# A change to a kernel

A Trainium2 kernel in raw Bass. Each change is traced through the code before it is run; then its result is given, and at the end why.

## The inputs

The reference program's inputs, by name, type and shape:

~~~text
x: float32 [384, 1024]
src: int32 [6528]
dst: int32 [6528]
edge_type_5: int32 [6528]
L0_gnn_edge_type_weights: float32 [4]
L0_gnn_wq: float32 [1024, 1024]
L0_gnn_bq: float32 [1024]
L0_gnn_wk: float32 [1024, 1024]
L0_gnn_bk: float32 [1024]
L0_gnn_wv: float32 [1024, 1024]
L0_gnn_bv: float32 [1024]
L0_gnn_wiq: float32 [1024, 1024]
L0_gnn_biq: float32 [1024]
L0_gnn_wik: float32 [1024, 1024]
L0_gnn_bik: float32 [1024]
L0_gnn_wiv: float32 [1024, 1024]
L0_gnn_biv: float32 [1024]
L0_gnn_wo: float32 [1024, 1024]
L0_gnn_bo: float32 [1024]
L0_ffn_clip_x: float32 [1]
L0_ffn_clip_down: float32 [1]
L0_ffn_w_gate: float32 [352, 1024]
L0_ffn_w_up: float32 [352, 1024]
L0_ffn_w_down: float32 [1024, 352]
~~~

## The kernel

This version passes the check below. Parts that the changes do not touch are left out, as marked.

~~~python
from contextlib import ExitStack
import concourse.bass as bass
from concourse import mybir
F32 = mybir.dt.float32
F32R = mybir.dt.float32r
BF16 = mybir.dt.bfloat16
F16 = mybir.dt.float16
I32 = mybir.dt.int32
ALU = mybir.AluOpType
ACT = mybir.ActivationFunctionType
X_AXIS = mybir.AxisListType.X
AXES = (X_AXIS, mybir.AxisListType.XY)
P = 128
N = 384
NT = N // P
C = 1024
KT = C // P
PAIRS = 8
D = 64
HC = C // 2
E = 6528
EPS = 7
EC = 8 * EPS
ONE_HOT = (7, 6)
I_F = 352
I_TILES = [(0, P), (P, P), (2 * P, I_F - 2 * P)]
IT = len(I_TILES)
RING = 4
STAGE = 2
CV, CIV, CQ, CK, CPAIR, CO = 0, 8, 16, 24, 32, 48
CHUNKS = 56
AHEAD = 2
MAGIC = 1.5 * 2.0 ** 23
NO_EDGE = -1e30
QMAX = 127.0
LN_EPS = 1e-5
SCALE = 1.0 / D ** 0.5
BIAS_V, BIAS_Q, BIAS_K, BIAS_IQ, BIAS_IK, BIAS_IV = (KT * i for i in range(6))
CODE_LOW = -108
def gnn_ffn(nc, x, weights, biases, bias_o, edge_cols, edge_rows, edge_w, clips,
            w_gate_up, w_down, key_rows, down_scale_row, out):
    with ExitStack() as ctx:
        def sb(name, shape, dt):
            return ctx.enter_context(nc.sbuf_tensor(name, shape, dt))
        def sem(name):
            return ctx.enter_context(nc.semaphore(name))
        X = sb("X", [P, NT, C], F32)
        XT = [sb(f"XT{i}", [P, KT, N], F32R) for i in range(2)]
        AT = [sb(f"AT{i}", [P, KT, N], F32R) for i in range(2)]
        QT = [sb(f"QT{i}", [P, KT, N], F32R) for i in range(2)]
# ... lines 51 to 54 left out
        PT = [[sb(f"PT{h}{i}", [P, NT, N], F32R) for i in range(2)] for h in range(2)]
        QP = [sb(f"QP{h}", [P, N], F32R) for h in range(2)]
        KH = [sb(f"KH{h}", [P, N], F32R) for h in range(2)]
        KL = [sb(f"KL{h}", [P, N], F32R) for h in range(2)]
        ROWS = [slice(h * D, h * D + D) for h in range(2)]
        VP = [sb(f"VP{i}", [P, NT, P], F32R) for i in range(2)]
        guT = sb("guT", [P, KT, 2 * I_F], BF16)
        wdT = sb("wdT", [P, IT, C], BF16)
        ident = sb("ident", [P, P], F32)
        wide = sb("wide", [P, 5 * P], BF16)
        tri = sb("tri", [P, P], BF16)
        iota = sb("iota", [P, N], F16)
# ... lines 67 to 87 left out
        PS = ctx.enter_context(nc.psum_tensor("PS", [P, 8, HC], F32))
        PROJ, TPOSE, SCORE, OUT = 0, 2, 4, 6
        ACC = 4
# ... lines 91 to 98 left out
        SM = [scratch[:, h * NT * N:(h + 1) * NT * N].rearrange("p (t n) -> p t n", t=NT) for h in range(2)]
# ... lines 100 to 112 left out
        WO, GATE, UP, DOWN, RED = (0, 4, 6), (0, 1, 2), (3, 6, 7), (0, 1, 2, 3, 6, 7), ((2, 3), (4, 5))
        def wo_chunk(c):
            if c < RING:
                return [ring[i][:, c, :] for i in range(2)]
            area, at_c = (QT, (c - RING) * C) if c < 7 else (AT, 0)
            return [area[i][:, :, :].rearrange("p k n -> p (k n)")[:, at_c:at_c + C] for i in range(2)]
        def xq_ps(b):
            return PS[:, 4 + b, :].bitcast(BF16)[:, 0:2 * N].rearrange("p (k n) -> p k n", k=2)
# ... lines 121 to 130 left out
        dve_chain = sem("dve_chain")
# ... lines 132 to 172 left out
        red_b = sem("red_b")
# ... lines 174 to 192 left out
            def __init__(self, eng, s):
                self.eng, self.sem, self.n = eng, s, 0
            def link(self, ins):
                ins.then_inc(self.sem, 1)
                self.n = self.n + 1
            def join(self):
                self.eng.wait_ge(self.sem, self.n)
            def step(self, ins):
                self.link(ins)
                self.join()
        block = ctx.enter_context(nc.Block())
        @block.sync
        def _(sp):
            def load(c, slot):
                sp.dma_start(stage[:, slot, :], weights[bass.ds(c, 1), :, :].rearrange("c p n -> p (c n)")
                             ).then_inc(stage_in[slot], 16)
            def load_ffn(i, j):
                slot = j % 2
                sp.wait_ge(ffn_q, 4 * i + (j + 1))
                buf = 2 if (i, j) == (0, 1) else slot
                if j < IT:
                    sp.dma_start(gu_in[buf], w_gate_up[bass.ds(IT * i + j, 1), :, :].rearrange(
                        "s p (b n) -> p (s b) n", b=2)
                                 ).then_inc(ffn_in[slot], 16)
                sp.dma_start(dn_in[buf], w_down[bass.ds(4 * i + j, 1), :, :].rearrange("s p n -> p (s n)")
                             ).then_inc(ffn_in[slot], 16)
# ... lines 219 to 222 left out
            def chunks(first, last):
                with sp.Fori(first // 2, last // 2) as i:
                    for j in range(2):
                        sp.wait_ge(w_low, 2 * i + (j - 1))
                        load(2 * i + j, j)
# ... lines 228 to 231 left out
            def keys_and_chunks(first, last):
                with sp.Fori(first, last) as i:
                    for j in range(2):
                        sp.wait_ge(key_used, 2 * i + (j + 1))
                        sp.dma_start(key_bc[:, j, :, :], key_rows[bass.ds((2 * i + j) * EPS, EPS), :].unsqueeze(0)
                                     .to_broadcast([P, EPS, P])).then_inc(key_in[j], 16)
                        sp.wait_ge(w_low, 2 * i + (j + 3))
                        load(2 * i + (j + 4), j)
# ... lines 240 to 260 left out
            for m in range(NT):
                for hf in range(2):
                    cs = slice(hf * HC, (hf + 1) * HC)
                    sp.wait_ge(y_out[hf], m + 1)
                    sp.dma_start(out[m * P:(m + 1) * P, cs], X[:, m, cs]).then_inc(out_done, 16)
            sp.wait_ge(out_done, 16 * 2 * NT)
        @block.gpsimd
        def _(pool):
            pool.memset(ident[:, :], 0.0).then_inc(consts, 1)
            pool.memset(wide[:, :], 0.0).then_inc(consts, 1)
            pool.memset(tri[:, :], 1.0).then_inc(consts, 1)
            pool.memset(ones[:, :], 1.0).then_inc(consts, 1)
# ... lines 273 to 276 left out
            pool.affine_select(out=ident[:, :], in_=ident[:, :], compare_op=ALU.not_equal, fill=1.0,
                               base=0, pattern=[[-1, P]], channel_multiplier=1).then_inc(consts, 1)
            pool.affine_select(out=wide[:, 2 * P:3 * P], in_=wide[:, 2 * P:3 * P], compare_op=ALU.not_equal,
                               fill=1.0, base=0, pattern=[[-1, P]], channel_multiplier=1).then_inc(consts, 1)
            pool.affine_select(out=tri[:, :], in_=tri[:, :], compare_op=ALU.is_ge,
# ... lines 282 to 285 left out
            def low(c, slot):
                pool.wait_ge(w_high, c + 1)
                pool.tensor_tensor(ring[1][:, slot, :], stage[:, slot % STAGE, :],
                                   ring[0][:, slot, :].bitcast(F32), ALU.subtract).then_inc(w_low, 1)
            for c in range(CIV):
# ... lines 291 to 294 left out
                if c >= 2:
                    m, hf = (c - 2) // 2, c % 2
                    cs = slice(hf * HC, (hf + 1) * HC)
                    pool.tensor_tensor(X[:, m, cs], X[:, m, cs], bo_bc[:, cs], ALU.add).then_inc(bo_added, 1)
            with pool.Fori(0, 6) as i:
# ... lines 300 to 303 left out
            def spare_low(c):
                pool.wait_ge(w_high, c + 1)
                high, low_part = wo_chunk(c - CO)
                pool.tensor_tensor(low_part, stage[:, c % STAGE, :], high.bitcast(F32), ALU.subtract).then_inc(w_low, 1)
            def pair_v(u):
                pool.wait_ge(o_full, 2 * u + 1)
                pool.tensor_copy(VP[0][:, :, :], V2[:, :, bass.ds(u * P, P)]).then_inc(vp_high, 1)
                pool.wait_ge(vp_high, u + 1)
                pool.sem_inc(vp_seen, 1)
                pool.tensor_tensor(VP[1][:, :, :], V2[:, :, bass.ds(u * P, P)],
                                   VP[0][:, :, :].bitcast(F32), ALU.subtract).then_inc(vp_low, 1)
# ... lines 315 to 331 left out
        def _(act):
# ... lines 333 to 344 left out
            def high(c2, c, slot):
                act.wait_ge(stage_in[slot % STAGE], 16 * (c2 + 1))
                act.wait_ge(w_used, c + 1)
                act.activation(ring[0][:, slot, :], stage[:, slot % STAGE, :], ACT.Copy).then_inc(w_high, 1)
            def spare_high(c):
                act.wait_ge(stage_in[c % STAGE], 16 * (c // 2 + 1))
                act.wait_ge(w_used, RING + (CO if c == CHUNKS - 1 else CO - 1))
                act.activation(wo_chunk(c - CO)[0], stage[:, c % STAGE, :], ACT.Copy).then_inc(w_high, 1)
            def t_take(tau, bank, dst):
                act.wait_ge(t_full, tau + 1)
                act.activation(dst, PS[:, bank, 0:N], ACT.Copy).then_inc(t_high, 1)
# ... lines 356 to 362 left out
            def early(dst, chunk0, bias0):
                with act.Fori(0, 2) as i:
                    for j in range(4):
                        high(2 * i + ((chunk0 + AHEAD + j) // 2), 4 * i + (chunk0 + AHEAD + j), (j + AHEAD) % RING)
                        act.wait_ge(w_used, 4 * i + (RING + chunk0 + j + 1))
                        act.activation(dst[0][:, bass.ds(4 * i + j, 1), :].rearrange("p k n -> p (k n)"),
                                       PS[:, PROJ + j % 2, 0:N], ACT.Identity,
                                       bias=bias[:, bass.ds(4 * i + (bias0 + j), 1)]).then_inc(proj_high, 1)
# ... lines 371 to 394 left out
            def q_high(t):
                act.wait_ge(w_used, 2 * t + (RING + CPAIR + 1))
                for h, r in enumerate(ROWS):
                    ins = act.activation(QP[h][r, :], PS[r, PROJ, 0:N], ACT.Identity,
                                         bias=bias[r, bass.ds(t + BIAS_IQ, 1)])
                ins.then_inc(proj_high, 1)
            def k_high(t):
                act.wait_ge(w_used, 2 * t + (RING + CPAIR + 2))
                for h, r in enumerate(ROWS):
                    for to in (ROWS[1 - h], r):
                        ins = act.activation(KH[h][to, :], PS[r, PROJ + 1, 0:N], ACT.Identity,
                                             bias=bias[r, bass.ds(t + BIAS_IK, 1)])
                ins.then_inc(proj_high, 1)
            def exps(p, h):
                act.wait_ge(nb_ready, 2 * p + (h + 1))
                for m in range(NT):
                    ins = act.activation(SM[h][:, m, :], SM[h][:, m, :], ACT.Exp, scale=SCALE,
                                         bias=smx[:, 1, h * NT + m:h * NT + m + 1],
                                         accum_out=smx[:, 2, h * NT + m:h * NT + m + 1])
                ins.then_inc(exp_done, 1)
            def o_take(u, h):
                r = slice(h * D, h * D + D)
                act.wait_ge(o_full, 2 * u + (h + 2))
                act.activation(XT[0][r, bass.ds(u, 1), :].rearrange("p k n -> p (k n)"), PS[r, OUT + h, 0:N],
                               ACT.Identity, bias=bias[r, bass.ds(u + BIAS_IV, 1)]).then_inc(o_high, 1)
            def probs_high(u, first, last):
                for n in range(first, last):
                    t_take(6 * u + (8 + n), TPOSE + n % 2, PT[n // NT][0][:, n % NT, :])
# ... lines 423 to 432 left out
            def pair(u, half, c, slot):
                probs_high(u, 2, 4)
                k_high(u + 1)
                probs_high(u, 4, 6)
                high(half, c, slot)
                o_take(u, 0)
                high(half, c + 1, slot + 1)
                exps(u + 1, 0)
                q_high(u + 2)
                exps(u + 1, 1)
                probs_high(u + 1, 0, 2)
                o_take(u, 1)
# ... lines 445 to 462 left out
            o_take(7, 0)
            o_take(7, 1)
            chain.step(act.activation(rs[:, 4, :], kinds[:, 0:NT], ACT.Sqrt))
            for m in range(NT):
                act.wait_ge(var_ready, NT + m + 1)
                act.activation(rs[:, 1, m:m + 1], rs[:, 0, m:m + 1], ACT.Sqrt).then_inc(root_ready, 1)
                act.activation(V2[:, m, :], X[:, m, :], ACT.Identity, bias=nmean[:, m:m + 1]).then_inc(centred, 1)
            chain.step(act.activation(rs[:, 4, :], kinds[:, 0:NT], ACT.Sigmoid))
            act.wait_ge(centred, NT)
            act.wait_ge(x_scaled, 1)
            for hf in range(2):
                for m in range(NT):
                    half = V2[:, m, hf * HC:(hf + 1) * HC]
                    act.activation(half, half, ACT.Copy, scale=rs[:, 5, m:m + 1]).then_inc(t_ready, 1)
            for k in range(KT // 2):
                act.wait_ge(xqt_full, k + 1)
                act.activation(xqT[:, 2 * k:2 * k + 2, :], xq_ps(k % 2), ACT.Copy).then_inc(xqt_evac, 1)
            act.wait_ge(scales_ready, 1)
            for i, (_, iw) in enumerate(I_TILES):
                act.wait_ge(gu_full, i + 1)
                act.activation(sig[0:iw, i, :], PS[0:iw, GATE[i], 0:N], ACT.Sigmoid,
                               scale=wsc[0:iw, 2, i:i + 1]).then_inc(sig_ready, 1)
            act.wait_ge(h_scale, 1)
            for i, (_, iw) in enumerate(I_TILES):
                act.activation(hid[0:iw, i, :], hid[0:iw, i, :], ACT.Copy,
                               scale=gmx[0:iw, 12:13]).then_inc(ht_ready, 1)
            act.wait_ge(dsbc_in, 16)
            act.activation(ds_bc, ds_bc, ACT.Copy, scale=gmx[:, 10:11]).then_inc(ds_scaled, 1)
        @block.tensor
        def _(pe):
            pe.sem_inc(w_used, RING)
            pe.sem_inc(oh_used, EPS)
            pe.sem_inc(o_full, 1)
            pe.wait_ge(consts, 10)
            for m in range(NT):
                pe.wait_ge(y_ready, m + 1)
                for k in range(KT):
                    ins = pe.transpose(PS[:, k, m * P:(m + 1) * P], V2[:, m, k * P:(k + 1) * P], ident[:, :])
                    if m == NT - 1:
                        ins.then_inc(t_full, 1)
            def passes(outs, lhs, rhs, start, stop):
                for n, (a, b) in enumerate(((0, 0), (0, 1), (1, 0))):
                    ins = pe.matmul(outs, lhs[a], rhs[b], start=start and n == 0, stop=stop and n == 2,
                                    skip_group_check=True)
                return ins
            def begin(c, a):
                pe.wait_ge(w_low, c + 1)
                if a is not None:
                    pe.wait_ge(proj_low, a + 1)
            def part(slot, bank, src, ks, after=None, turned=False):
                w = [ring[i][:, slot, :].rearrange("p (k o) -> p k o", k=KT) for i in range(2)]
                for k in ks:
                    if turned:
                        pe.wait_ge(t_low, k + 3)
                    ins = passes(PS[:, PROJ + bank, 0:N], [w[i][:, k, :] for i in range(2)],
                                 [src[i][:, k, :] for i in range(2)], k == 0, k == KT - 1)
                    if after and k < KT - 1:
                        after(k)
                return ins
            def finish(ins):
                ins.then_inc(w_used, 1)
            def project(c, a, slot, src):
                begin(c, a)
                finish(part(slot, slot % 2, src, range(KT)))
            with pe.Fori(0, 2) as i:
                for j in range(4):
                    begin(4 * i + j, 4 * i + j)
                    pe.wait_ge(t_low, j + 3)
                    finish(part(j, j % 2, XT, range(KT), turned=j == 0))
            def ffn_turn(i, j):
                pe.wait_ge(ffn_q, 4 * i + (j + 3))
                pe.wait_ge(ffn_evac, 4 * i + (j + 1))
                if j < IT:
                    iw = I_TILES[j][1]
                    for k in range(KT):
                        pe.transpose(gu_ps[:, k, 0:iw], gu_q[0:iw, k // 4, k % 4 * P:(k % 4 + 1) * P], wide[0:iw, 2 * P:2 * P + iw])
                for t, (i0, iw) in enumerate(I_TILES):
                    ins = pe.transpose(dn_ps[0:iw, t, :], dn_q[:, i0:i0 + iw], wide[:, 2 * P:3 * P])
                ins.then_inc(ffn_full, 1)
            with pe.Fori(0, 2) as i:
                for j in range(4):
                    pe.wait_ge(w_low, 4 * i + (CIV + j + 1))
                    pe.wait_ge(proj_low, 2 * j + 4)
                    w = [ring[s][:, j, :].rearrange("p (k o) -> p k o", k=2) for s in range(2)]
                    for k2 in range(2):
                        k = 2 * j + k2
                        for m in range(NT):
                            if k == 0:
                                pe.wait_ge(acc_free, NT * i + (m + 1))
                            ins = passes(PS[:, ACC + m, :], [AT[s][:, k, m * P:(m + 1) * P] for s in range(2)],
                                         [w[s][:, k2, :] for s in range(2)], k == 0, k == KT - 1)
                    ins.then_inc(w_used, 1)
                    ffn_turn(i, j)
            pe.wait_ge(acc_free, 3 * NT)
            pe.wait_ge(diag_ready, 1)
            for s in range(NT):
                pe.matmul(PS[:, ACC + s, 0:N], diag[:, :], wide[:, (2 - s) * P:(5 - s) * P], start=True, stop=False,
                          skip_group_check=True)
            def edge(e, slot):
                pe.wait_ge(oh_ready, e + 1)
                for s in range(NT):
                    ins = pe.matmul(PS[:, ACC + s, 0:N], onehot[:, slot, 0, s * P:(s + 1) * P],
                                    onehot[:, slot, 1, :], start=False, stop=False, skip_group_check=True)
                ins.then_inc(oh_used, 1)
            with pe.Fori(0, 2) as i:
                for j in range(4):
                    first = 2 * sum(ONE_HOT) * i + (sum(ONE_HOT) * (j // 2) + ONE_HOT[0] * (j % 2))
                    begin(4 * i + (CQ + j), 4 * i + (8 + j))
                    finish(part(j, j % 2, XT, range(KT), lambda k: edge(first + k, k) if k < ONE_HOT[j % 2] else None))
            for s in range(NT):
                ins = pe.matmul(PS[:, ACC + s, 0:N], wide[:, 0:P], wide[:, 0:N], start=False, stop=True,
                                skip_group_check=True)
            ins.then_inc(code_full, 1)
            with pe.Fori(0, 2) as i:
                for j in range(4):
                    project(4 * i + (CK + j), 4 * i + (16 + j), j, XT)
            pe.wait_ge(ffn_evac, 8 + 1)
            pe.transpose(PS[0:KT, TPOSE, 0:P], dsc[:, 1, :], ident[:, :]).then_inc(ds_turned, 1)
            def score(p, m):
                for h in range(2):
                    pe.wait_ge(s_free, 6 * p + (2 * m + h + 1))
                    for k in (KH, KL):
                        ins = pe.matmul(PS[:, SCORE + h, 0:N], QP[h][:, m * P:(m + 1) * P], k[h][:, :],
                                        start=k is KH, stop=k is KL)
                    ins.then_inc(s_full, 1)
            def turn_probs(u, h, m):
                if m == 0:
                    pe.wait_ge(p_ready, 2 * u + (h + 1))
                pe.wait_ge(t_low, 6 * u + (8 + 3 * h + m + 1))
                for n in range(NT):
                    ins = pe.transpose(PS[:, TPOSE + (h * NT + m) % 2, n * P:(n + 1) * P],
                                       SM[h][:, n, m * P:(m + 1) * P], ident[:, :])
                ins.then_inc(t_full, 1)
            def weigh(u, h):
                pe.wait_ge(vp_low, u + 1)
                pe.wait_ge(t_low, 6 * u + (8 + 3 * h + 3 + 2))
                pe.wait_ge(o_low, 2 * u + (h + 1))
                for m in range(NT):
                    ins = passes(PS[:, OUT + h, 0:N], [VP[s][:, m, :] for s in range(2)],
                                 [PT[h][s][:, m, :] for s in range(2)], m == 0, m == NT - 1)
                ins.then_inc(o_full, 1)
            project(32, 24, 0, QT)
            project(33, 25, 1, AT)
            begin(34, 26)
            part(2, 0, QT, range(0, 4))
            pe.wait_ge(proj_low, 26 + 2)
            score(0, 0)
            part(2, 0, QT, range(4, 6))
            score(0, 1)
            finish(part(2, 0, QT, range(6, 8)))
            score(0, 2)
            begin(35, 27)
            part(3, 1, AT, range(0, 6))
            turn_probs(0, 0, 0)
            turn_probs(0, 0, 1)
            finish(part(3, 1, AT, range(6, 8)))
            def pair(u, c0, slot0):
                a0 = 2 * u + 28
                begin(c0, a0)
                part(slot0, 0, QT, range(0, 4))
                turn_probs(u, 0, 2)
                turn_probs(u, 1, 0)
                part(slot0, 0, QT, range(4, 6))
                turn_probs(u, 1, 1)
                turn_probs(u, 1, 2)
                finish(part(slot0, 0, QT, range(6, 8)))
                weigh(u, 0)
                pe.wait_ge(proj_low, a0 + 2)
                score(u + 1, 0)
                begin(c0 + 1, a0 + 1)
                part(slot0 + 1, 1, AT, range(0, 1))
                score(u + 1, 1)
                part(slot0 + 1, 1, AT, range(1, 2))
                score(u + 1, 2)
                part(slot0 + 1, 1, AT, range(2, 6))
                weigh(u, 1)
                finish(part(slot0 + 1, 1, AT, range(6, 8)))
                turn_probs(u + 1, 0, 0)
                turn_probs(u + 1, 0, 1)
            with pe.Fori(0, 3) as i:
                for b in range(2):
                    pair(2 * i + b, 4 * i + (36 + 2 * b), 2 * b)
            def output(m, hf, j):
                w = [chunk[:, :].rearrange("p (k o) -> p k o", k=2) for chunk in wo_chunk(4 * hf + j)]
                if m == 0:
                    pe.wait_ge(w_low, CO + 4 * hf + j + 1)
                    pe.wait_ge(o_low, 4 * (j + 1) + 2)
                for k2 in range(2):
                    k = 2 * j + k2
                    ins = passes(PS[:, WO[m] + hf, :], [XT[i][:, k, m * P:(m + 1) * P] for i in range(2)],
                                 [w[i][:, k2, :] for i in range(2)], k == 0, k == KT - 1)
                if j == 3:
                    ins.then_inc(wo_full, 1)
            pe.wait_ge(proj_low, 39 + 2)
            output(0, 0, 0)
            turn_probs(6, 0, 2)
            turn_probs(6, 1, 0)
            output(0, 0, 1)
            turn_probs(6, 1, 1)
            turn_probs(6, 1, 2)
            pe.wait_ge(proj_low, 40 + 2)
            score(7, 0)
            score(7, 1)
            weigh(6, 0)
            score(7, 2)
            weigh(6, 1)
            output(0, 0, 2)
            turn_probs(7, 0, 0)
            turn_probs(7, 0, 1)
            output(0, 1, 0)
            turn_probs(7, 0, 2)
            turn_probs(7, 1, 0)
            output(0, 1, 1)
            turn_probs(7, 1, 1)
            turn_probs(7, 1, 2)
            weigh(7, 0)
            output(0, 1, 2)
            weigh(7, 1)
            for m in range(NT):
                for hf in range(2):
                    for j in range(3 if m == 0 else 0, 4):
                        output(m, hf, j)
            def reduce_max(n):
                row, all_rows = RED[n]
                for i in range(3):
                    pe.wait_ge(red_t, 3 * n + i + 1)
                    ins = pe.transpose(PS[0:1, row, i * P:(i + 1) * P], gmx[:, 4 * n + i:4 * n + i + 1], ident[:, :])
                ins.then_inc(red_b, 1)
                pe.wait_ge(red_m, n + 1)
                pe.matmul(PS[:, all_rows, 0:1], ones[:, :], gmx[0:1, 8:9], start=True, stop=True).then_inc(red_b, 1)
            reduce_max(0)
            def turn_ints(k):
                pe.wait_ge(xq_ready, k // 2 * NT + NT)
                if k >= 2:
                    pe.wait_ge(xqt_evac, k - 1)
                for k2 in range(2):
                    for m in range(NT):
                        cs = slice((k % 2 * 2 + k2) * P, (k % 2 * 2 + k2 + 1) * P)
                        ins = pe.transpose(xq_ps(k % 2)[:, k2, m * P:(m + 1) * P], xq[k // 2][:, m, cs],
                                           wide[:, 2 * P:3 * P])
                ins.then_inc(xqt_full, 1)
            for hf in range(2):
                turn_ints(2 * hf)
                turn_ints(2 * hf + 1)
                pe.wait_ge(xqt_evac, 2 * hf + 2)
                for g in range(2):
                    for i, (i0, iw) in enumerate(I_TILES):
                        for k in range(4 * hf, 4 * hf + 4):
                            ins = pe.matmul(PS[0:iw, (GATE, UP)[g][i], 0:N], guT[:, k, g * I_F + i0:g * I_F + i0 + iw],
                                            xqT[:, k, :], start=(k == 0), stop=(k == KT - 1), skip_group_check=True)
                        if hf == 1:
                            ins.then_inc(gu_full, 1)
            reduce_max(1)
            for t in range(2 * NT):
                m, hf = t // 2, t % 2
                for i, (_, iw) in enumerate(I_TILES):
                    if t == 0:
                        pe.wait_ge(hq_ready, i + 1)
                    ins = pe.matmul(PS[:, DOWN[t], :], hq[0:iw, i, m * P:(m + 1) * P],
                                    wdT[0:iw, i, hf * HC:(hf + 1) * HC], start=(i == 0), stop=(i == IT - 1))
                ins.then_inc(d_full, 1)
        @block.vector
        def _(dve):
            chain = Chain(dve, dve_chain)
            dve.sem_inc(t_low, 2)
            dve.sem_inc(proj_low, 2)
            dve.sem_inc(acc_free, NT)
            dve.sem_inc(key_used, 2)
            dve.sem_inc(ffn_q, 2)
            dve.sem_inc(ffn_evac, 1)
            dve.sem_inc(s_free, 2)
            dve.sem_inc(o_low, 2)
            def moments(m):
                for g in range(2):
                    chain.link(dve.bn_stats(stats[:, m, g, :], X[:, m, g * HC:(g + 1) * HC]))
                chain.join()
                chain.step(dve.bn_aggr(mv[:, m, :], stats[:, m, :, :].rearrange("p a b -> p (a b)")))
                dve.tensor_scalar(rs[:, 0, m:m + 1], mv[:, m, 1:2], LN_EPS, None, ALU.add).then_inc(var_ready, 1)
            def norm(n, m):
                v, root, inv, two = (rs[:, c, m:m + 1] for c in range(4))
                dve.wait_ge(root_ready, NT * n + m + 1)
                chain.step(dve.reciprocal(inv, root))
                chain.step(dve.scalar_tensor_tensor(two, inv, v, root, ALU.mult, ALU.add))
                chain.step(dve.tensor_scalar(two, two, 0.5, None, ALU.mult))
                chain.step(dve.reciprocal(inv, two))
                dve.tensor_scalar(V2[:, m, :], X[:, m, :], mv[:, m, 0:1], inv,
                                  ALU.subtract, ALU.mult).then_inc(y_ready, 1)
            for m in range(NT):
                dve.wait_ge(x_in[m], 16)
                moments(m)
                if m:
                    norm(0, m - 1)
            norm(0, NT - 1)
            dve.wait_ge(edges_in, 2 * 16)
            dve.scalar_tensor_tensor(key_row[:, :], edge_row[:, 0, :], float(N), edge_row[:, 1, :],
                                     ALU.mult, ALU.add).then_inc(keys_made, 1)
            def t_rest(tau, bank, high, low):
                dve.wait_ge(t_high, tau + 1)
                dve.tensor_tensor(low, PS[:, bank, 0:N], high.bitcast(F32), ALU.subtract).then_inc(t_low, 1)
            for k in range(KT):
                t_rest(k, k, XT[0][:, k, :], XT[1][:, k, :])
            SRC, DST, KEY, TYP, NEG, VAL = range(6)
            chain.link(dve.tensor_copy(ecol[:, SRC, :], edges[:, 0, :]))
            chain.link(dve.tensor_copy(ecol[:, DST, :], edges[:, 1, :]))
            chain.step(dve.tensor_scalar(ecol[:, TYP, :], edges[:, 2, :], 4.0, -1.0, ALU.min, ALU.add))
            chain.link(dve.scalar_tensor_tensor(ecol[:, KEY, :], ecol[:, SRC, :], float(N), ecol[:, DST, :],
                                                ALU.mult, ALU.add))
            chain.step(dve.tensor_scalar(ecol[:, NEG, :], ecol[:, TYP, :], 0.0, 4.0, ALU.is_lt, ALU.mult))
            chain.step(dve.tensor_tensor(ecol[:, TYP, :], ecol[:, TYP, :], ecol[:, NEG, :], ALU.add))
            chain.step(dve.tensor_scalar(ecol[:, TYP, :], ecol[:, TYP, :], 0.25, 1.0, ALU.mult, ALU.add))
            dve.wait_ge(consts, 10)
            chain.step(dve.tensor_scalar(code_e[:, :], code_e[:, :], 23, None, ALU.logical_shift_left))
            chain.link(dve.tensor_tensor(ecol[:, VAL, :], ecol[:, TYP, :], code_e[:, :].bitcast(F32), ALU.mult))
            chain.link(dve.tensor_copy(iota[:, :], iota_i))
            chain.link(dve.memset(gmx[:, 4:4 + IT], 0.0))
            dve.tensor_scalar(diag[:, :], ident[:, :], 1.75 * 2.0 ** (CODE_LOW - 4), None,
                              ALU.mult).then_inc(diag_ready, 1)
            for h in range(2):
                chain.link(dve.memset(KL[h][ROWS[1 - h], :].bitcast(F32), 0.0))
            def tile_low(a, k, b, dst, col):
                dve.wait_ge(proj_high, a + 1)
                at_k = [dst[s][:, bass.ds(k, 1), :].rearrange("p k n -> p (k n)") for s in range(2)]
                dve.scalar_tensor_tensor(at_k[1], PS[:, PROJ + b, 0:N], bias[:, bass.ds(col, 1)],
                                         at_k[0].bitcast(F32), ALU.add, ALU.subtract).then_inc(proj_low, 1)
            dve.wait_ge(small_in, 3 * 16)
            def to_ints(both, turned):
                for src, _, sc, col in both:
                    chain.link(dve.tensor_reduce(sc[:, 0, col], src, AXES[len(src.shape) - 2], ALU.max, apply_absolute_value=True))
                chain.join()
                for _, _, sc, col in both:
                    chain.link(dve.tensor_scalar(sc[:, 1, col], sc[:, 0, col], 1.0 / QMAX, None, ALU.mult))
                chain.join()
                for _, _, sc, col in both:
                    chain.link(dve.reciprocal(sc[:, 2, col], sc[:, 1, col]))
                chain.join()
                for src, _, sc, col in both:
                    chain.link(dve.tensor_scalar(src, src, sc[:, 2, col], MAGIC, ALU.mult, ALU.add))
                chain.join()
                dve.wait_ge(ffn_evac, turned)
                for src, q, _, _ in both:
                    ins = dve.tensor_scalar(q, src, MAGIC, None, ALU.subtract)
                ins.then_inc(ffn_q, 1)
            def later_edge(s, b, n):
                dve.wait_ge(key_in[b], n)
                cols = bass.ds(s * EPS, EPS) if not isinstance(s, int) else slice(s * EPS, (s + 1) * EPS)
                dve.wait_ge(key_used, s + 2)
                chain.step(dve.tensor_tensor(same[:, :, :], key_bc[:, b, :, :],
                                             ecol[:, KEY, cols].unsqueeze(2).to_broadcast([P, EPS, P]),
                                             ALU.is_equal))
                chain.step(dve.tensor_tensor(same[:, :, :], same[:, :, :],
                                             tri[:, :].unsqueeze(1).to_broadcast([P, EPS, P]), ALU.mult))
                dve.tensor_reduce(dup[:, cols], same[:, :, :], X_AXIS, ALU.max).then_inc(key_used, 1)
            def ffn_step(i, j):
                dve.wait_ge(ffn_in[j % 2], [64 * i + 32, 48 * i + 32, 64 * i + 64, 48 * i + 48][j])
                buf = 2 if (i, j) == (0, 1) else j % 2
                gu = [(gu_in[buf], gu_q, wsc, bass.ds(IT * i + j, 1))] if j < IT else []
                to_ints(gu + [(dn_in[buf], dn_q, dsc, bass.ds(4 * i + j, 1))], 4 * i + (j + 1))
            base = chain.n
            with dve.Fori(0, 3) as i:
                for b in range(2):
                    chain.n = 4 * i + (base + 2 * b)
                    tile_low(2 * i + b, 2 * i + b, b, AT, 2 * i + (BIAS_V + b))
                    later_edge(2 * i + b, b, 16 * i + 16)
            chain.n = base + 12
            tile_low(6, 6, 0, AT, BIAS_V + 6)
            later_edge(6, 0, 4 * 16)
            ffn_step(0, 0)
            tile_low(7, 7, 1, AT, BIAS_V + 7)
            ffn_step(0, 1)
            later_edge(7, 1, 4 * 16)
            dve.wait_ge(key_used, 8 + 2)
            chain.step(dve.tensor_scalar(dup[:, :], dup[:, :], -1.0, 1.0, ALU.mult, ALU.add))
            chain.step(dve.tensor_tensor(ecol[:, VAL, :], ecol[:, VAL, :], dup[:, :], ALU.mult))
            for s in range(2, 8):
                ffn_step(s // 4, s % 4)
            dve.wait_ge(ffn_full, 8)
            def one_hot(first, before, n):
                for s in range(n):
                    e = first + s
                    dve.wait_ge(oh_used, before + (min(s, ONE_HOT[1] - 1) + 1 + EPS))
                    dve.tensor_scalar(onehot[:, s, 0, :], iota[:, :], ecol[:, SRC, bass.ds(e, 1)],
                                      ecol[:, VAL, bass.ds(e, 1)], ALU.is_equal, ALU.mult)
                    dve.tensor_scalar(onehot[:, s, 1, :], iota[:, :], ecol[:, DST, bass.ds(e, 1)],
                                      None, ALU.is_equal).then_inc(oh_ready, 1)
            def q_tile(s, b):
                tile_low(s + 8, s, b, QT, s + BIAS_Q)
            ROUND = sum(ONE_HOT)
            one_hot(0, -EPS, ONE_HOT[0])
            with dve.Fori(0, 3) as i:
                one_hot(ROUND * i + ONE_HOT[0], ROUND * i, ONE_HOT[1])
                q_tile(2 * i, 0)
                one_hot(ROUND * i + ROUND, ROUND * i + ONE_HOT[0], ONE_HOT[0])
                q_tile(2 * i + 1, 1)
            one_hot(3 * ROUND + ONE_HOT[0], 3 * ROUND, ONE_HOT[1])
            q_tile(6, 0)
            q_tile(7, 1)
            dve.wait_ge(soft_in, 2)
            chain.step(dve.scalar_tensor_tensor(ew[:, 4, :], ew[:, 0, :], 0.0, ew[:, 3, :], ALU.max, ALU.add))
            chain.step(dve.tensor_scalar(ew[:, 5, :], ew[:, 4, :], 1.0 / SCALE, None, ALU.mult))
            chain.step(dve.tensor_scalar(clip[:, 2, :], clip[:, 1, :], 1.0, None, ALU.add))
            chain.step(dve.reciprocal(clip[:, 3, :], clip[:, 2, :]))
            chain.step(dve.tensor_scalar(clip[:, 2, :], clip[:, 3, :], 1.0 / QMAX, None, ALU.mult))
            code = PS[:, ACC:ACC + NT, 0:N]
            dve.wait_ge(code_full, 1)
            kind = SM[0].bitcast(I32)
            chain.step(dve.tensor_scalar(kind, code.bitcast(I32), 21, 3, ALU.logical_shift_right, ALU.bitwise_and))
            chain.step(dve.tensor_scalar(mask, code, 0.0, NO_EDGE, ALU.is_equal, ALU.mult))
            base = chain.n
            with dve.Fori(0, 4) as w:
                chain.n = 2 * w + base
                tile_low(2 * w + 16, 2 * w, 0, AT, 2 * w + BIAS_K)
                chain.step(dve.tensor_scalar(SM[1], kind, kinds[:, bass.ds(w, 1)], ew[:, 5, bass.ds(w, 1)],
                                             ALU.is_equal, ALU.mult))
                tile_low(2 * w + 17, 2 * w + 1, 1, AT, 2 * w + (BIAS_K + 1))
                chain.step(dve.tensor_tensor(mask, mask, SM[1], ALU.add))
            chain.n = base + 8
            dve.wait_ge(ds_turned, 1)
            dve.tensor_copy(ds_row[:, :], PS[0:KT, TPOSE, 0:P]).then_inc(ds_made, 1)
            def q_low(t):
                dve.wait_ge(proj_high, 2 * t + 25)
                for h, r in enumerate(ROWS):
                    ins = dve.scalar_tensor_tensor(QP[h][ROWS[1 - h], :], PS[r, PROJ, 0:N],
                                                   bias[r, bass.ds(t + BIAS_IQ, 1)],
                                                   QP[h][r, :].bitcast(F32), ALU.add, ALU.subtract)
                ins.then_inc(proj_low, 1)
            def k_low(t):
                dve.wait_ge(proj_high, 2 * t + 26)
                for h, r in enumerate(ROWS):
                    ins = dve.scalar_tensor_tensor(KL[h][r, :], PS[r, PROJ + 1, 0:N], bias[r, bass.ds(t + BIAS_IK, 1)],
                                                   KH[h][r, :].bitcast(F32), ALU.add, ALU.subtract)
                ins.then_inc(proj_low, 1)
            def masked(p, m):
                for h in range(2):
                    dve.wait_ge(s_full, 6 * p + (2 * m + h + 1))
                    dve.sem_inc(s_seen, 1)
                    dve.tensor_tensor_reduce(SM[h][:, m, :], PS[:, SCORE + h, 0:N], mask[:, m, :], 1.0, -3e38,
                                             ALU.add, ALU.max, smx[:, 0, h * NT + m:h * NT + m + 1]
                                             ).then_inc(s_free, 1)
            def negate(p):
                dve.wait_ge(s_free, 6 * p + (6 + 2))
                for h in range(2):
                    hs = slice(h * NT, (h + 1) * NT)
                    dve.tensor_scalar(smx[:, 1, hs], smx[:, 0, hs], -SCALE, None, ALU.mult).then_inc(nb_ready, 1)
            def normalise(p, h):
                hs = slice(h * NT, (h + 1) * NT)
                dve.wait_ge(exp_done, 2 * p + (h + 1))
                chain.step(dve.reciprocal(smx[:, 3, hs], smx[:, 2, hs]))
                for m in range(NT):
                    ins = dve.tensor_scalar(SM[h][:, m, :], SM[h][:, m, :], smx[:, 3, h * NT + m:h * NT + m + 1],
                                            None, ALU.mult)
                ins.then_inc(p_ready, 1)
            def o_rest(u, h):
                r = slice(h * D, h * D + D)
                at_u = [XT[s][r, bass.ds(u, 1), :].rearrange("p k n -> p (k n)") for s in range(2)]
                dve.wait_ge(o_high, 2 * u + (h + 1))
                dve.scalar_tensor_tensor(at_u[1], PS[r, OUT + h, 0:N], bias[r, bass.ds(u + BIAS_IV, 1)],
                                         at_u[0].bitcast(F32), ALU.add, ALU.subtract).then_inc(o_low, 1)
# ... lines 920 to 928 left out
            def probs_low(u, first, last):
                for n in range(first, last):
                    t_rest(6 * u + (8 + n), TPOSE + n % 2, PT[n // NT][0][:, n % NT, :], PT[n // NT][1][:, n % NT, :])
            probs_low(0, 0, 2)
            def pair(u, proj=True):
                probs_low(u, 2, 4)
                k_low(u + 1)
# ... lines 936 to 957 left out
            def greatest(n):
                row, all_rows = RED[n]
                dve.wait_ge(red_b, 2 * n + 1)
                dve.tensor_reduce(gmx[0:1, 8:9], PS[0:1, row, 0:3 * P], X_AXIS, ALU.max).then_inc(red_m, 1)
                dve.wait_ge(red_b, 2 * n + 2)
                chain.step(dve.tensor_tensor(gmx[:, 9 + n:10 + n], PS[:, all_rows, 0:1], clip[:, 2, n:n + 1], ALU.mult))
            most, least, over, under = (smx[:, c, :] for c in range(4))
            for m in range(NT):
                mean, inv = mv[:, m, 0:1], rs[:, 2, m:m + 1]
                for hf in range(2):
                    t = 2 * m + hf
                    cs = slice(hf * HC, (hf + 1) * HC)
                    dve.wait_ge(wo_full, t + 1)
                    dve.sem_inc(s_seen, 1)
                    chain.step(dve.tensor_tensor_reduce(X[:, m, cs], PS[:, WO[m] + hf, :], X[:, m, cs], 1.0, -3e38,
                                                        ALU.add, ALU.max, most[:, t:t + 1]))
                    chain.link(dve.bn_stats(stats[:, m, hf, :], X[:, m, cs]))
                    if t < 2 * NT - 1:
                        chain.link(dve.tensor_reduce(least[:, t:t + 1], X[:, m, cs], X_AXIS, ALU.min))
# ... lines 977 to 999 left out
            def round_off(src, dst):
                chain.step(dve.tensor_scalar(src, src, QMAX, -QMAX - 1.0, ALU.min, ALU.max))
                return dve.tensor_scalar(dst, src, MAGIC, MAGIC, ALU.add, ALU.subtract)
            for hf in range(2):
                for m in range(NT):
                    dve.wait_ge(t_ready, NT * hf + m + 1)
                    round_off(V2[:, m, hf * HC:(hf + 1) * HC], xq[hf][:, m, :]).then_inc(xq_ready, 1)
            for i, (_, iw) in enumerate(I_TILES):
                sg, ht = sig[0:iw, i, :], hid[0:iw, i, :]
# ... lines 1009 to 1012 left out
            for i, (_, iw) in enumerate(I_TILES):
                ht = hid[0:iw, i, :]
                dve.wait_ge(gu_full, IT + i + 1)
                chain.step(dve.scalar_tensor_tensor(ht, PS[0:iw, UP[i], 0:N], wsc[0:iw, 2, IT + i:IT + i + 1], ht,
                                                    ALU.mult, ALU.mult))
                dve.tensor_reduce(gmx[0:iw, 4 + i:5 + i], ht, X_AXIS, ALU.max, apply_absolute_value=True
                                  ).then_inc(red_t, 1)
            greatest(1)
# ... lines 1021 to 1033 left out
NAMES = ["x", "weights", "biases", "bias_o", "edge_cols", "edge_rows", "edge_w", "clips",
# ... lines 1035 to 1039 left out
    def tiles(w):
        return np.asarray(w).reshape(KT, P, KT, P).transpose(0, 3, 2, 1).reshape(KT, P, C)
    def halves(w):
        return np.asarray(w).reshape(2, HC, 4, 2, P).transpose(0, 2, 4, 3, 1).reshape(8, P, C)
# ... lines 1044 to 1062 left out
def kernel(**inputs):
# ... lines 1064 to 1068 left out
    args = [nc.dram_tensor(f"in_{n}", arrays[f"in_{n}"].shape, mybir.dt.from_np(arrays[f"in_{n}"].dtype),
                           kind="ExternalInput").ap() for n in NAMES]
    key_rows = nc.dram_tensor("key_rows", (EC, P), F32, kind="Internal").ap()
    down_scale_row = nc.dram_tensor("down_scale_row", (C,), F32, kind="Internal").ap()
    out = nc.dram_tensor("out", (N, C), F32, kind="ExternalOutput").ap()
# ... lines 1074 to 1077 left out
~~~

## The check

Each version is built for the chip and then run in the instruction-level simulator with its race detector on. The run must end, and the outputs must be finite and agree with the reference within bounds. A version can fail by a data race, a semaphore race, a deadlock, NaN or inf, wrong values, a read of memory that it has not written, or a refusal by the build. The simulator fills memory that was never written with NaN and refuses most reads of bytes that still belong to an earlier tile.

## Change 1, to the kernel above

~~~diff
--- before.py
+++ after.py
@@ -660,10 +660,10 @@
             output(0, 0, 1)
             turn_probs(6, 1, 1)
             turn_probs(6, 1, 2)
+            weigh(6, 0)
             pe.wait_ge(proj_low, 40 + 2)
             score(7, 0)
             score(7, 1)
-            weigh(6, 0)
             score(7, 2)
             weigh(6, 1)
             output(0, 0, 2)
@@ -678,9 +678,12 @@
             weigh(7, 0)
             output(0, 1, 2)
             weigh(7, 1)
-            for m in range(NT):
+            output(1, 0, 0)
+            output(0, 0, 3)
+            output(0, 1, 3)
+            for m in range(1, NT):
                 for hf in range(2):
-                    for j in range(3 if m == 0 else 0, 4):
+                    for j in range(1 if (m, hf) == (1, 0) else 0, 4):
                         output(m, hf, j)
             def reduce_max(n):
                 row, all_rows = RED[n]
@@ -690,7 +693,11 @@
                 ins.then_inc(red_b, 1)
                 pe.wait_ge(red_m, n + 1)
                 pe.matmul(PS[:, all_rows, 0:1], ones[:, :], gmx[0:1, 8:9], start=True, stop=True).then_inc(red_b, 1)
+            def keep_clock(n):
+                for _ in range(n):
+                    pe.matmul(PS[:, RED[1][1], P:P + N], wide[:, 0:P], wide[:, P:P + N], start=True, stop=True)
             reduce_max(0)
+            keep_clock(14)
             def turn_ints(k):
                 pe.wait_ge(xq_ready, k // 2 * NT + NT)
                 if k >= 2:
@@ -712,7 +719,9 @@
                                             xqT[:, k, :], start=(k == 0), stop=(k == KT - 1), skip_group_check=True)
                         if hf == 1:
                             ins.then_inc(gu_full, 1)
+            keep_clock(6)
             reduce_max(1)
+            keep_clock(8)
             for t in range(2 * NT):
                 m, hf = t // 2, t % 2
                 for i, (_, iw) in enumerate(I_TILES):
~~~

### Trace

1. The diff, hunk by hunk; all four hunks are in the PE stream.
- Hunk 1: `weigh(6, 0)` moves ahead of `pe.wait_ge(proj_low, 40 + 2)` and `score(7, 0)`. It touches bank `OUT + 0` = 6, `VP`, `PT[0]`, and `vp_low`, `t_low`, `o_low`, `o_full`.
- Hunk 2: `output(1, 0, 0)` moves ahead of `output(0, 0, 3)` and `output(0, 1, 3)`. It writes bank `WO[1] + 0` = 4, reads `XT[i][:, 0:2, 128:256]` and `wo_chunk(0)`, and bears on the order of `wo_full`.
- Hunk 3: new `keep_clock(n)`, a matmul with `start=True, stop=True` into `PS[:, RED[1][1], P:P + N]`, which is bank 5, columns 128..511, from `wide`. `keep_clock(14)` follows `reduce_max(0)`.
- Hunk 4: `keep_clock(6)` before `reduce_max(1)` and `keep_clock(8)` after it, also into bank 5.

2. Can `weigh(6, 0)` be met at its new place? It waits `vp_low` >= 7, `t_low` >= 36 + 8 + 0 + 5 = 49, and `o_low` >= 13.
- `t_low` starts at 2, so 49 means `t_rest` up to tau 46. With tau = 6·6 + 8 + n, that is n = 2, which is `turn_probs(6, 0, 2)`, already issued.
- `vp_low` 7 needs `pair_v(6)`, which waits `o_full` >= 13. `o_full` is 1 plus 12 from `weigh(0..5, ·)`, all issued in the loop.
- `o_low` 13 is 2 plus 11 increments, the eleventh from `o_rest(5, 0)`.
- The steady `pair` already has the order `turn_probs(u, 1, 2)`, `weigh(u, 0)`, wait on `proj_low`, `score(u + 1, 0)`. ACT's printed `pair` takes `o_take(u, 0)` before `exps(u + 1, 0)`, which suits this order.
- The ACT and DVE tails for pair 6 are partly left out. The printed waits close no cycle.

3. Does the earlier `weigh(6, 0)` lose an order it needed? Bank 6 was last read by `o_take(5, 0)` and `o_rest(5, 0)`, both covered by `o_low` >= 13. The `proj_low` wait protects `QP`, `KH` and `KL`, which `weigh` does not read. `o_full` still counts (6,0) before (6,1). This hunk holds.

4. Is bank 4 free for `output(1, 0, 0)`? Bank 4 is `SCORE + 0`, read by `masked(7, m)`. The chain is `s_free` >= 50, then `negate(7)`, `nb_ready`, `exps(7, ·)`, `normalise`, `p_ready`, and PE has already waited `p_ready` >= 15 in `turn_probs(7, 0, 0)`. All reads of bank 4 finish before that.
- With `m == 1` there are no waits of its own. `XT` tiles 0 and 1 were covered by `o_low` >= 6 in `output(0, 0, 0)`, and `wo_chunk(0)` by `w_low` >= 49.
- `output(0, 0, 3)` writes bank 0 and `output(0, 1, 3)` bank 1, so the open group in bank 4 keeps its written-bits. The loop resumes at j = 1, k = 2, with `start` false.
- `wo_full` increments in the order (0,0), (0,1), (1,0), (1,1), (2,0), (2,1), matching `t = 2 * m + hf`.
- The group for (2, 0) in bank 6 still follows `output(0, 0, 3)`, which waits `o_low` >= 18.

5. Are the `keep_clock` operands legal and written? `wide` is `[P, 5 * P]` BF16, so columns 128..511 are in range. The output is 384 fp32 columns inside one bank of 512. `wide` is written by `memset` and `affine_select`, behind `pe.wait_ge(consts, 10)`. These matmuls carry no increment and no wait.

6. `keep_clock(14)` against earlier readers of bank 5. Bank 5 is `WO[1] + 1`, read by DVE at t = 3 in `tensor_tensor_reduce(X[:, m, cs], PS[:, WO[m] + hf, :], ...)` under `chain.step`. `reduce_max(0)` waits `red_m` >= 1, given by `greatest(0)`, which is defined to run on DVE after its wait on `red_b`. The call of `greatest(0)` and the first three `red_t` increments are left out. `greatest(0)` itself reads banks 2 and 3 (`RED[0]`), not bank 5. No fault shows here.

7. `keep_clock(14)` against later writers. `turn_ints(1)` writes `xq_ps(1)`, bank 5, after these matmuls on the same engine. The Trainium skill, "TensorE: Matmul & The Clock Gate", states that matmuls start and end in program order, so the transposes land last. The bf16 view covers the first 1536 bytes and the transposes overwrite all of it. ACT reads it only after `xqt_full`, which rides on a later PE instruction.

8. `keep_clock(6)` against ACT. The last ACT read of bank 5 is k = 3, `xq_ps(1)`, which brings `xqt_evac` to 4. PE waits `xqt_evac` >= 2·1 + 2 = 4 before the hf = 1 matmuls. Later, ACT reads `GATE` banks 0, 1, 2 and DVE reads `UP` banks 3, 6, 7, none of them bank 5. The following matmul in `reduce_max(1)` restarts column 0 of bank 5 with `start=True`. Closed by the `xqt_evac` wait.

9. `keep_clock(8)` against `greatest(1)`. `RED[1]` = (4, 5).
- `reduce_max(1)` ends with the matmul into `PS[:, 5, 0:1]`, which takes `red_b` to 4.
- DVE runs `dve.wait_ge(red_b, 2 * n + 2)` = 4, then reads `PS[:, all_rows, 0:1]`, bank 5, on all 128 partitions.
- PE has no wait after that matmul and issues eight matmuls of 384 columns into bank 5, columns 128..511, on all 128 partitions.
- PE's next wait is `hq_ready` >= 1 in the down loop, after the eight. The eight therefore come after the increment that releases DVE and are not ordered with DVE's read in either direction.
- The bytes are disjoint: column 0 against columns 128..511. `start=True` clears bits and not data, so column 0 keeps its value.
- The Trainium skill, "PSUM — Partial Sum Buffer", states that a TensorE write and a VectorE read in one bank and quadrant collide even at disjoint columns, and that the guard has to be by bank. Here all four quadrants are shared.
- In the passing version the next PE writes went to `DOWN` banks (0, 1, 2, 3, 6, 7), behind `hq_ready`, so bank 5 was left to DVE. The added matmuls remove that.

10. The rest. `DOWN` excludes bank 5, so the down matmuls are unaffected. No semaphore count changes and no memory is allocated.

11. Weighing. Hunks 1 and 2 keep their waits, and `keep_clock(14)` and `keep_clock(6)` are closed as far as the printed lines show. `keep_clock(8)` writes bank 5 unordered against the DVE read in `greatest(1)`, and both start from the same increment of `red_b`, so the missing order holds on every schedule. Because the columns are disjoint, the values alone would come out right, and the Trainium skill does not say at what granularity the race detector compares PSUM accesses. The forecast is a data race in the form of a PSUM bank conflict on bank 5.

Verdict before the run: it fails with a data race (chance of passing: 27 in 100).

### Result

The version failed with a data race.

~~~text
PsumBankConflict: PSUM bank conflict (core 0): DVE READ(PS) and the earlier PE WRITE(PS) both use PSUM bank 5, partitions 0-31, and nothing orders them: the earlier instruction is PE instruction #1999 and engine DVE is only synchronized with PE instructions through #1991.
Prior Instruction I-2991 :  PE Matmult out=[dt.float32@PS_set+2688:[[4096, 128], [1, 384]]] in=[dt.bfloat16@wide_set+128:[[640, 128], [1, 384]], dt.bfloat16@wide_set:[[640, 128], [1, 128]]] start_tensor_calc=True stop_tensor_calc=True tile_size=(128, 128) tile_position=(0, 0) 
Current Instruction I-4371 : DVE TensorTensor wait:S[red_b]>=4 out=[dt.float32@gmx_set+10:[[13, 128], [1, 1]]] in=[dt.float32@PS_set+2560:[[4096, 128], [1, 1]], dt.float32@clip_set+5:[[8, 128], [1, 1]]] op=AluOpType.mult  update:S[dve_chain]++1
~~~

## Trying a fix

Step 9 found this. PE #1991 is the `red_b` matmul and #1999 the last of `keep_clock(8)`; PS_set+2688 is bank 5, column 128, and DVE's +2560 its column 0. Bank 4 suits: `red_m` >= 2 already ends its DVE read.

~~~diff
--- before.py
+++ after.py
@@ -696,5 +696,5 @@
             def keep_clock(n):
                 for _ in range(n):
-                    pe.matmul(PS[:, RED[1][1], P:P + N], wide[:, 0:P], wide[:, P:P + N], start=True, stop=True)
+                    pe.matmul(PS[:, RED[1][0], P:P + N], wide[:, 0:P], wide[:, P:P + N], start=True, stop=True)
             reduce_max(0)
             keep_clock(14)
~~~

All three `keep_clock` calls now write bank 4. The first follows `red_m` >= 1, the second `xqt_evac` >= 4, the third `red_m` >= 2, which `greatest(1)` raises on its read of bank 4. Later `DOWN` matmuls avoid bank 4, and no count or allocation changes. The residual risk is a left-out reader of bank 4, or a fault in the earlier hunks' tails that this one hid; both look small. Chance of passing: 90 in 100.

The patched version passed the check.

The run confirms that bank 4 closes the fault; no chip ran it. The patch is a cure: the eight fillers leave the bank that DVE reads and start after its read of bank 4. It adds no wait and gives up no filler or reordering. The first two calls moved along although no run blamed them; aiming only `keep_clock(8)` at bank 4 should also do. That the first call comes after DVE's read of bank 4 at `t` = 2 rests on the left-out call of `greatest(0)`. The reorderings passed only together with the rest.

## Why change 1 failed

The deciding rule is in the Trainium skill, "PSUM — Partial Sum Buffer": two engines in one bank and quadrant have to be ordered even at disjoint columns. Before the change, PE's next writes after `reduce_max(1)` went to `DOWN` banks, behind `hq_ready`, which left bank 5 to DVE.

A chip would be harmed when the accesses overlap: the page reports `PSUM_COLLISION`, status 1004, and mostly wrong data for the reader (not run).

The trace in hindsight. The step on `keep_clock(8)` (step 9) decided it, with the bank, the wait `red_b` >= 4 and the disjoint columns.

Step 11's "the values alone would come out right" holds only for stored bytes; the PSUM page says colliding readers mostly get wrong data. Its "both start from the same increment of `red_b`" is loose: only DVE waits for that increment, while PE's fillers merely follow the matmul that carries it.

The message settles step 11's doubt: the detector reports by bank and partitions, although the columns are disjoint. Steps 2, 4 and 6 rested on left-out lines (the tails of pairs 6 and 7, the call of `greatest(0)` and the first `red_t` increments). The patched version keeps both reorderings and passed.

To carry over. Where two engines access one PSUM bank and quadrant, reads and writes alike, something has to order the two accesses; disjoint columns do not separate them. A matmul placed after the one whose increment releases another engine's access is not ordered with that access by the increment, so something else has to order the two, such as a wait that covers that access, or the matmul has to write another bank or quadrant.
